# Attention phase rescheduled: query and key rows stored and stacked separately, layer-norm moments moved earlier, gathers and residual adds re-spread over the steps

A Trainium2 kernel in raw Bass, reviewed for correctness before it was run.

## The reference

~~~python
import numpy as np
import jax
import jax.numpy as jnp
def _softmax(x, axis=-1):
    return jax.nn.softmax(x, axis=axis)
def _gelu(x):
    return jax.nn.gelu(x, approximate=True)
def _silu(x):
    return jax.nn.silu(x)
def _sigmoid(x):
    return jax.nn.sigmoid(x)
def _layernorm(x, axis=-1, eps=1e-05):
    m = jnp.mean(x, axis=axis, keepdims=True)
    v = jnp.var(x, axis=axis, keepdims=True)
    return (x - m) / jnp.sqrt(v + eps)
def _scatter_add(tgt, idx, src, axis=0):
    return tgt.at[idx].add(src)
def _segment_sum(src, seg, n):
    return jax.ops.segment_sum(src, seg, n)
kernel_name = 'mk_macaron_d1_jaxref_r8_ac37a9'
def setup_inputs(seed: int=0):
    np.random.seed(seed)
    _w = jnp.asarray
    def _L0_attn_setup():
        import jax, jax.numpy as jnp
        import numpy as np
        D_MODEL = 128
        NUM_HEADS = 16
        D_K = D_MODEL // NUM_HEADS
        BATCH, SEQ = (2, 256)
        key = jax.random.key(seed)
        k = jax.random.split(key, 5)
        std = np.sqrt(2.0 / (D_MODEL + D_MODEL)).astype(np.float32)
        return {'x': jax.random.normal(k[0], (BATCH, SEQ, D_MODEL), dtype=jnp.float32), 'WQ': jax.random.normal(k[1], (D_MODEL, D_MODEL), dtype=jnp.float32) * std, 'WK': jax.random.normal(k[2], (D_MODEL, D_MODEL), dtype=jnp.float32) * std, 'WV': jax.random.normal(k[3], (D_MODEL, D_MODEL), dtype=jnp.float32) * std, 'WO': jax.random.normal(k[4], (D_MODEL, D_MODEL), dtype=jnp.float32) * std}
    _L0_attn_in = _L0_attn_setup()
    def _L0_ffn_setup():
        import jax, jax.numpy as jnp
        import numpy as np
        B, T, D, H, E, TOPK = (2, 256, 128, 256, 8, 2)
        key = jax.random.key(seed)
        ks = jax.random.split(key, 5)
        s_in = 1.0 / np.sqrt(D)
        s_hid = 1.0 / np.sqrt(H)
        return {'x': jax.random.normal(ks[0], (B, T, D), dtype=jnp.float32), 'gate_w': jax.random.normal(ks[1], (E, D), dtype=jnp.float32) * s_in, 'w1': jax.random.normal(ks[2], (E, H, D), dtype=jnp.float32) * s_in, 'w2': jax.random.normal(ks[3], (E, D, H), dtype=jnp.float32) * s_hid, 'w3': jax.random.normal(ks[4], (E, H, D), dtype=jnp.float32) * s_in}
    _L0_ffn_in = _L0_ffn_setup()
    _d = {'L0_attn_x': _L0_attn_in['x'], 'L0_attn_WQ': _L0_attn_in['WQ'], 'L0_attn_WK': _L0_attn_in['WK'], 'L0_attn_WV': _L0_attn_in['WV'], 'L0_attn_WO': _L0_attn_in['WO'], 'L0_ffn_gate_w': _L0_ffn_in['gate_w'], 'L0_ffn_w1': _L0_ffn_in['w1'], 'L0_ffn_w2': _L0_ffn_in['w2'], 'L0_ffn_w3': _L0_ffn_in['w3']}
    _x0 = _d['L0_attn_x']
    _d['L0_attn_x'] = jax.random.normal(jax.random.fold_in(jax.random.key(seed), 1), (16, 256, 128), dtype=_x0.dtype)
    del _x0
    return _d
def reference(L0_attn_x, L0_attn_WQ, L0_attn_WK, L0_attn_WV, L0_attn_WO, L0_ffn_gate_w, L0_ffn_w1, L0_ffn_w2, L0_ffn_w3):
    def _L0_attn_ref(x, WQ, WK, WV, WO):
        import jax, jax.numpy as jnp
        import numpy as np
        D_MODEL = 128
        NUM_HEADS = 16
        D_K = D_MODEL // NUM_HEADS
        BATCH, SEQ = (2, 256)
        B, S, E = x.shape
        mask = jnp.where(jnp.triu(jnp.ones((S, S), dtype=bool), k=1), -jnp.inf, 0.0).astype(x.dtype)
        def heads(W):
            return (x @ W).reshape(B, S, NUM_HEADS, D_K).transpose(0, 2, 1, 3)
        Q, K, V = (heads(WQ), heads(WK), heads(WV))
        score = jnp.einsum('bhqd,bhkd->bhqk', Q, K) / jnp.sqrt(jnp.asarray(D_K, x.dtype))
        score = score + mask
        score = score - jnp.max(score, axis=-1, keepdims=True)
        score = jnp.exp(score)
        score = score / jnp.sum(score, axis=-1, keepdims=True)
        out = jnp.einsum('bhqk,bhkd->bhqd', score, V)
        out = out.transpose(0, 2, 1, 3).reshape(B, S, E)
        return out @ WO
    def _L0_ffn_ref(x, gate_w, w1, w2, w3):
        import jax, jax.numpy as jnp
        import numpy as np
        B, T, D, H, E, TOPK = (2, 256, 128, 256, 8, 2)
        b, t, d = x.shape
        flat = x.reshape(-1, d)
        probs = jax.nn.softmax(flat @ gate_w.T, axis=-1)
        weights, idx = jax.lax.top_k(probs, TOPK)
        weights = weights / jnp.sum(weights, axis=-1, keepdims=True)
        combine = jnp.sum(jax.nn.one_hot(idx, E, dtype=flat.dtype) * weights[..., None], axis=1)
        h1 = jnp.einsum('nd,ehd->neh', flat, w1)
        h3 = jnp.einsum('nd,ehd->neh', flat, w3)
        y = jnp.einsum('neh,edh->ned', jax.nn.silu(h1) * h3, w2)
        out = jnp.einsum('ned,ne->nd', y, combine)
        return out.reshape(b, t, d)
    x = L0_attn_x
    x = x + 0.5 * _L0_ffn_ref(_layernorm(x, axis=-1), L0_ffn_gate_w, L0_ffn_w1, L0_ffn_w2, L0_ffn_w3)
    x = x + _L0_attn_ref(_layernorm(x, axis=-1), L0_attn_WQ, L0_attn_WK, L0_attn_WV, L0_attn_WO)
    x = x + 0.5 * _L0_ffn_ref(_layernorm(x, axis=-1), L0_ffn_gate_w, L0_ffn_w1, L0_ffn_w2, L0_ffn_w3)
    return x
_drawn_inputs = setup_inputs
def setup_inputs(seed=0):
    import zlib
    import numpy as np
    out = dict(_drawn_inputs(seed))
    spreads = {}
    factors = {}
    for name, (base, spread) in spreads.items():
        noise = np.random.default_rng([zlib.crc32(name.encode()), seed]).standard_normal(out[name].shape)
        drawn = base * np.exp(spread * noise) if base else spread * noise
        out[name] = jnp.asarray(drawn.astype(out[name].dtype))
    for name, factor in factors.items():
        out[name] = (out[name] * factor).astype(out[name].dtype)
    return out
~~~

## The kernel before

This version passed the check below.

Parts that the change does not touch are left out, as marked.

~~~python
from contextlib import ExitStack
import numpy as np
import concourse.bass as bass
from concourse import mybir
F32 = mybir.dt.float32
F16 = mybir.dt.float16
BF16 = mybir.dt.bfloat16
I32 = mybir.dt.int32
ALU = mybir.AluOpType
ACT = mybir.ActivationFunctionType
AX = mybir.AxisListType
P = 128
D = 128
SEQ = 256
HEADS, DK = 16, 8
E, HID = 8, 256
TILES = 4
GTOK = TILES * P
CHUNKS = E * HID // P
LAG = 3
HG = 4
PAIRS = 8
HALF = 64
WSCALE = 256.0
EPS = 1e-5
NEG = -1.0e30
MLIMIT = 60000.0
SM_SCALE = DK ** -0.5
SLOTS = 256
GROUPS = 8
ALL = GROUPS * TILES
R0 = (0, 16, 0, 16)
RT = (12, 16, 16, 10)
SETS, SECOND = 4, 2
D0 = (12, 26)
DT = (4, 6)
BLOCKS = tuple(n // 2 for n in DT)
NT = tuple((2 * n * P + E * (SLOTS - 1)) // SLOTS for n in RT)
NTMAX = max(NT)
RTMAX = max(RT)
ETILES = RTMAX * P // SLOTS
Y_TILE = tuple(sum(NT[:s]) for s in range(SETS))
Y_SECOND = Y_TILE[SECOND]
Y_DENSE = (0, E * BLOCKS[0])
U_TILE = tuple(y + E * BLOCKS[0] for y in Y_TILE)
U_SECOND = U_TILE[SECOND]
U_DENSE = (0, E * BLOCKS[0] + sum(NT))
U_END = U_DENSE[1] + E * BLOCKS[1]
T_DENSE = (0, BLOCKS[0])
A_TILE = tuple(sum(RT[:s]) for s in range(SETS))
D_H = 2
D_HID = 4
D_Y = 2
D_IO = 4
D_YG = 4
D_XT = 6
D_YW = 2
D_S = 1
D_ST = 1
D_PT = 4
D_O = 1
# ... lines 62 to 65 left out
def build_macaron(nc, x_in, w_up1, w_up3, w_down, w_small, out, batches):
# ... lines 67 to 69 left out
    sorted_x = [nc.dram_tensor(f"sorted_x{k}", (rows[k], 2 * D), F16, kind="Internal").ap() for k in range(SETS)]
    qk_rows = [nc.dram_tensor(f"qk_rows{k}", (P, 4, GTOK), F16, kind="Internal").ap() for k in range(2)]
    sorted_y = [nc.dram_tensor(f"sorted_y{k}", (rows[k], D), F32, kind="Internal").ap() for k in range(SETS)]
    ctx = ExitStack()
    with ctx:
        def sb(name, shape, dt):
            return ctx.enter_context(nc.sbuf_tensor(name, shape, dt))
        def sem(name):
            return ctx.enter_context(nc.semaphore(name))
        X = sb("X", [P, groups * TILES * D], F32)
# ... lines 80 to 85 left out
        NSMALL = 4 * D + E
# ... lines 87 to 175 left out
        bank = ctx.enter_context(nc.psum_tensor("bank", [P, 8, 512], F32))
        B_H1, B_H3, B_T = 0, 2, 5
        B_Y = 6, 7
        B_S, B_ST, B_O = 0, 2, 5
# ... lines 180 to 242 left out
        m_combined = sem("m_combined")
        clamp_done = sem("clamp_done")
        m_placed = sem("m_placed")
        st_ready = sem("st_ready")
        exp_done = sem("exp_done")
        pv_done = sem("pv_done")
        o_copied = sem("o_copied")
        m1_ready = sem("m1_ready")
        m1_freed = sem("m1_freed")
        rden_done = sem("rden_done")
        on_done = sem("on_done")
        x_attn = sem("x_attn")
        qk_stored = sem("qk_stored")
        zc_done = [sem("zc_done0"), sem("zc_done1")]
        vaug_set = sem("vaug_set")
        zc_set = sem("zc_set")
        out_done = sem("out_done")
        held = sem("held")
        def hold(eng, what, value):
            eng.wait_ge(what, value)
            eng.sem_inc(held, 1)
        def no_use(eng, use, count):
            if count is m1_freed:
                eng.wait_ge(m1_freed, use)
                eng.wait_ge(m1_ready, use + 1)
            eng.sem_inc(count, 1)
        CONSTS = 22
        block = ctx.enter_context(nc.Block())
        M0_ATT = 2
        FIRST = 10
        ROUTED = FIRST
# ... lines 274 to 276 left out
        M0_SUMS = 0, 1, M0_ATT + 36, M0_ATT + 47
        def m0_use(g, which=0):
            if g < 2 or g == 2 and which < 3:
                return M0_ATT + 4 * g + which
# ... lines 281 to 298 left out
        EARLY = 2 * TILES
        ADD_STEPS = RT[1] // 2
        GATHERS = ([(0, t, k) for t in range(RT[0]) for k in range(2)],
# ... lines 302 to 306 left out
        assert gather_unit(1, len(GATHERS[1]) - 1) + LAG < U_END
        def add_units(b):
            return [(1, 2 * b + v) for v in (0, 1)]
        def b_ok(b):
            return not isinstance(b, int) or b < batches
        def G_ok(g):
            return not isinstance(g, int) or g < groups
        AHEAD = 4
# ... lines 315 to 318 left out
        def score_banks(n):
            return B_S if n % 2 == 0 else B_ST
        def m1_use(b):
            return 4 * b - 1
        def max_use(b):
            return m1_use(b) + 2
        M1_TAIL = m1_use(batches)
        LATE, BY_POOL = GROUPS - 2, 4
# ... lines 327 to 331 left out
        FRONT = HG // 2
        @block.sync
        def _(sp):
            xv = x_in.rearrange("(t p) d -> p t d", p=P)
            Xv = X[:, :].rearrange("p (t d) -> p t d", d=D)
            for g in range(groups):
                sp.dma_start(Xv[:, g * TILES:(g + 1) * TILES, :], xv[:, g * TILES:(g + 1) * TILES, :])\
                    .then_inc(x_loaded[g], 16)
                if g == 0:
                    sp.dma_start(wsmall_f[:, :], w_small).then_inc(small_loaded, 16)
            def fill(k):
                sp.dma_start(sorted_x[k].rearrange("(t p) d -> p t d", p=P),
                             zeros[:, :].unsqueeze(1).broadcast_to([P, rows[k] // P, 2 * D])).then_inc(zeroed[k], 16)
            sp.wait_ge(consts, 1)
            fill(0)
            for m in range(4):
# ... lines 348 to 355 left out
            def blank_keys():
                sp.wait_ge(w_lo, 13)
                for par in range(2):
                    for side, what in ((0, zeros), (1, ones_h)):
                        sp.dma_start(zc[:, par, side].rearrange("p a b -> p (a b)").rearrange("p (n c) -> p n c", c=2 * D),
                                     what[:, :].unsqueeze(1).broadcast_to([P, 16, 2 * D])).then_inc(zc_set, 16)
            sp.wait_ge(consts, 18)
            blank_values()
            blank_keys()
            def load(s, i):
                x, loaded, _ = x_place(s, i)
                if tile_before(s, i) is not None:
                    sp.wait_ge(h3_ready, done(tile_before(s, i)))
                sp.dma_start_transpose(x, sorted_x[s][i * SLOTS:(i + 1) * SLOTS, :]).then_inc(loaded, 16)
            def store(s, i):
                y, _ = y_place(s, i)
                sp.wait_ge(y_copied, done(Y_TILE[s] + i, D_Y))
                sp.dma_start(sorted_y[s][i * SLOTS:(i + 1) * SLOTS, :].rearrange("(u p) d -> p u d", p=P), yb[:, y])\
                    .then_inc(y_stored[y], 16)
            def keep_products(g, par):
                hold(sp, m0_freed, m0_use(g, 2) + 1)
                for half in range(2):
                    if not isinstance(g, int) or g > 1:
                        hold(sp, zc_done[half], 48 * (g - 1))
                sp.dma_start(qk_rows[par], qksplit[:, par]).then_inc(qk_stored, 16)
            def stack(g, par, half):
                hold(sp, qk_stored, 16 * (g + 1))
                if not isinstance(g, int) or g > 1:
                    hold(sp, st_ready, done(PAIRS * (2 * g - 3) + 4 * half + 3))
                src = qk_rows[par].rearrange("(h i) c t -> i c h t", i=2 * DK)
                pairs = slice(4 * half, 4 * half + 4)
                for r, parts in enumerate((slice(1, 3), slice(1, 4, 2), slice(0, 3, 2))):
                    for side in range(2):
                        part = (parts.start, (parts.start + (parts.step or 1)))[side]
                        sp.dma_start(zc[r:P:8, par, side, pairs, :], src[:, part, pairs, :])\
                            .then_inc(zc_done[half], 16)
            def place_max(b, q):
                hold(sp, m1_freed, (max_use(b - 1) + 1) if not isinstance(b, int) or b > 0 else 1)
                e = q % 2
                for a in range(2):
                    r = HALF * (a + 1) - 1
                    sp.dma_start(zc[r:r + 1, (q // 2) % 2, 0, :, e * SEQ:(e + 1) * SEQ],
                                 negmax_t[a:HEADS:2, q % 2, :]).then_inc(m_placed, 16)
            def step(b, q, G):
                fresh = q % 2 == 1 and G_ok(G + 2)
                if b_ok(b + 1):
                    place_max(b + 1, q + 1)
                if fresh:
                    keep_products(G + 2, (q // 2) % 2)
                    for half in range(2):
                        stack(G + 2, (q // 2) % 2, half)
            def experts(tiles, beside=None, first_loads=lambda s, i: -D_XT):
                for k in range(-D_XT, len(tiles)):
                    for j, (s, i) in enumerate(tiles):
                        if max(j - D_XT, first_loads(s, i)) == k:
                            if i == 0:
                                sp.wait_ge(scattered[s], 16 * 2 * RT[s])
                            load(s, i)
                    if k >= LAG:
                        store(*tiles[k - LAG])
                    if beside:
                        beside(k)
                for tile in tiles[-LAG:]:
                    store(*tile)
            def first_groups(k):
                if k == Y_SECOND - LAG - 1:
                    keep_products(0, 0)
                if k == Y_SECOND - LAG:
                    sp.wait_ge(consts, CONSTS)
                    sp.wait_ge(zc_set, 64)
                    for half in range(2):
                        stack(0, 0, half)
            def second_set(s, i):
                return Y_TILE[s] - 2 + i // 3 if s > 0 else -D_XT
            experts([(s, i) for s in range(SECOND) for i in range(NT[s])], first_groups, second_set)
            keep_products(1, 1)
            place_max(0, 0)
            for half in range(2):
                stack(1, 1, half)
            for b in range(batches):
                step(b, b % 4, b // 2)
                if b in (2, 4):
                    fill(1 + b // 2)
            experts([(s, i) for s in (2, 3) for i in range(NT[s])])
            ov = out.rearrange("(t p) d -> p t d", p=P)
            def finished(t, n):
                sp.dma_start(ov[:, t:t + n, :], Xv[:, t:t + n, :]).then_inc(out_done, 16)
            def dense_finished(m):
                sp.wait_ge(y_added, done(Y_DENSE[1] + E * m + E - 1, D_Y))
                finished(D0[1] + 2 * m, 2)
            def routed_finished(s, t, n):
                sp.wait_ge(x_sum, 2 * (A_TILE[s] + t + n))
                finished(R0[s] + t, n)
            for t in range(0, 12, TILES):
# ... lines 450 to 456 left out
            dense_finished(2)
            sp.wait_ge(out_done, 16 * 10)
        @block.gpsimd
        def _(pool):
# ... lines 461 to 470 left out
            def routing_constants():
                ps.iota(rank[:, :, :], pattern=[[0, ALL], [-1, E]], base=E, channel_multiplier=0,
                        allow_small_or_imprecise_dtypes=True).then_inc(consts, 1)
                ps.memset(ones_b[:, :], 1.0).then_inc(consts, 1)
                ps.memset(earlier[:, :], 1.0).then_inc(consts, 1)
                ps.memset(chosen[:, RTMAX, :], 0.0).then_inc(consts, 1)
                ps.memset(before[:, :, :], 1.0).then_inc(consts, 1)
                ps.iota(bounds[:, :, :], pattern=[[0, E], [SLOTS, ETILES]], base=0, channel_multiplier=0,
                        allow_small_or_imprecise_dtypes=True).then_inc(consts, 1)
                ps.iota(tile_no[:, :, :], pattern=[[1, NTMAX], [0, E - 1]], base=0, channel_multiplier=0,
                        allow_small_or_imprecise_dtypes=True).then_inc(consts, 1)
                pool.wait_ge(consts, 13)
                ps.affine_select(out=earlier[:, :], in_=earlier[:, :], compare_op=ALU.is_ge, fill=0.0,
# ... lines 484 to 490 left out
            def masks():
# ... lines 492 to 496 left out
                ps.affine_select(out=causal_t[:, :, :], in_=causal_t[:, :, :], compare_op=ALU.is_ge, fill=NEG,
                                 base=-HALF, pattern=[[0, 2], [1, P + HALF]], channel_multiplier=-1)\
                    .then_inc(consts, 1)
            def layer_norm(n):
                hold(pool, ln_mean, TILES * (n + 1))
                ps.tensor_scalar(var_eps[:, :], meanvar[:, :, 1], EPS, None, ALU.add).then_inc(eps_added, 1)
                pool.wait_ge(eps_added, done(n))
                ps.tensor_tensor(rstd[:, :], var_eps[:, :], minus_half[:, :], ALU.pow).then_inc(rstd_done, 1)
            def route_norm(s, g, buf):
                n = GROUPS * s + g
                hold(pool, r_mean, TILES * (n + 1))
# ... lines 508 to 520 left out
            FREE = 12
            def batch_pace(b, u):
                pool.wait_ge(st_ready, done(PAIRS * b + u))
            def first_pace(n):
# ... lines 525 to 528 left out
            def scatter(s, t, pace=None, ks=range(2)):
# ... lines 530 to 533 left out
                for k in ks:
                    if pace is not None:
                        pace(2 * t + k)
                    ps.indirect_dma_start(
                        out=sorted_x[s],
                        out_offset=bass.IndirectOffsetOnAxis(ap=row[:, s, k, t:t + 1], axis=0),
                        in_=xs[:, R0[s] + t, :], in_offset=None).then_inc(scattered[s], 16)
            def gather(s, t, ks=range(2)):
                if t == 0 and 0 in ks:
                    for y in range(D_IO):
# ... lines 544 to 565 left out
            def clamp(b, q):
                hold(pool, m_combined, done(b))
                ps.tensor_scalar(negmax_h[:, q % 2],
                                 negmax[:, q % 2].rearrange("p h a s -> p s (h a)")[:, 0:2, :],
                                 -MLIMIT, MLIMIT, ALU.max, ALU.min).then_inc(clamp_done, 1)
            def normalise(n, t):
                if t == 0:
                    pool.wait_ge(rstd_done, done(n))
                ps.tensor_scalar(xn[:, t, :], X[:, (TILES * n + t) * D:(TILES * n + t + 1) * D], meanvar[:, t, 0:1],
                                 rstd[:, t:t + 1], ALU.subtract, ALU.mult).then_inc(xn_done, 1)
            def normalise_rows(g, buf, t):
                if t == 0:
                    pool.wait_ge(r_rstd_done, done(GROUPS + g))
                    pool.wait_ge(xs_lo, GROUPS + g)
                ps.tensor_scalar(r_xn[:, g % 2, t, :], X[:, (TILES * g + t) * D:(TILES * g + t + 1) * D],
                                 r_meanvar[:, buf, t, 0:1], r_rstd[:, buf, t:t + 1], ALU.subtract, ALU.mult)\
                    .then_inc(r_xn_done, 1)
            def step(b, q, G, scores=True, ln=True, gathers=(), route=None, scatters=(None, ())):
                first, moments = scatters
                own = route is not None and route[0] < BY_POOL
                for slot in range(PAIRS):
                    if slot == 3 and scores:
                        clamp(b + 1, q + 1)
                    if slot == 3 and q % 2 == 0 and ln:
                        layer_norm(G + 2)
                        for t in range(TILES):
                            normalise(G + 2, t)
                    if slot == 2 and own:
                        normalise_rows(*route, 0)
                    if slot == 3 and own:
                        for t in range(1, TILES):
                            normalise_rows(*route, t)
                    if gathers and slot in (0, 1, 4, 5):
                        batch_pace(b, slot)
                        gather(*gathers[slot // 4], [slot % 2])
                    if slot == 1 and route is not None:
                        route_norm(1, *route)
                    for n, u in enumerate(moments):
                        if u == slot:
                            batch_pace(b, u)
                            scatter(2, (first + n) // 2, ks=[(first + n) % 2])
            clamp(0, 0)
            sent = 0
            for b in range(batches):
                moments = () if b <= ROUTED else (3, 4, 5, 6, 7) if b == ROUTED + 1 \
                    else (0, 1, 2, 4, 5, 6, 7) if b + 1 < batches else (0, 1, 2, 3, 4, 5)
                step(b, b % 4, b // 2, scores=b + 1 < batches, ln=b // 2 + 2 < groups,
                     gathers=add_units(b) if b < ADD_STEPS else (),
                     route=(routed_in(b), b // 2 % 2) if routed_in(b) is not None else None, scatters=(sent, moments))
# ... lines 615 to 624 left out
        def _(act):
# ... lines 626 to 659 left out
            def transposed(g):
                act.wait_ge(m0_ready, done(m0_route(g)))
                s_.activation(xth[:, 0].rearrange("p a b -> p (a b)"), bank[:, B_M0, :].bitcast(F16),
                              ACT.Copy).then_inc(m0_freed, 1)
            def tanh(n, t0, count):
                act.wait_ge(gate_diff, n + 1)
# ... lines 666 to 743 left out
            def q_high(G, par):
                act.wait_ge(m0_ready, done(m0_use(G, 1)))
                s_.activation(qksplit[:, par, 1, :], bank[:, B_M0, :], ACT.Copy, scale=1.0 / WSCALE)\
                    .then_inc(m0_hi, 1)
            def k_high(G, par):
                act.wait_ge(m0_ready, done(m0_use(G, 2)))
                s_.activation(qksplit[:, par, 2, :], bank[:, B_M0, :], ACT.Copy, scale=1.0 / WSCALE)\
                    .then_inc(m0_hi, 1)
            def v_copy(G, par):
                act.wait_ge(m0_ready, done(m0_use(G, 3)))
                s_.activation(vaug[:, par, :, :, 0:DK],
                             bank[:, B_M0, :].rearrange("p (t h d) -> p t h d", t=TILES, d=DK),
                             ACT.Copy, scale=1.0 / WSCALE).then_inc(m0_freed, 1)
            def o_copy(b, q, half):
                act.wait_ge(pv_done, done(4 * b + 2 * half + 1, D_PT))
                s_.activation(ot[:, q % 2, 2 * half:2 * half + 2, :].rearrange("p a b -> p (a b)"),
                             bank[:, B_O, :], ACT.Copy).then_inc(o_copied, 1)
# ... lines 761 to 766 left out
            def on_copy(use):
                act.wait_ge(m1_ready, done(use))
                s_.activation(ob[:, :], bank[:, B_M1, 0:SEQ], ACT.Copy).then_inc(m1_freed, 1)
            def step(b, q, G, prev=True, route=None, ready=None):
                late = route is not None and route < LATE
                for u in range(PAIRS):
# ... lines 773 to 851 left out
        def _(dve):
# ... lines 853 to 936 left out
            def places(s):
# ... lines 938 to 946 left out
                v_.scalar_tensor_tensor(place[:, 0:n, :],
                                        start[:, :].unsqueeze(1).broadcast_to([P, n, E]), float(SLOTS),
                                        bank[:, B_M0, 0:n * E].rearrange("p (a b) -> p a b", b=E),
                                        ALU.mult, ALU.add).then_inc(m0_freed, 1)
            def rows_of_tokens(s):
                n = RT[s]
                dve.wait_ge(m0_freed, M0_SUMS[s] + 1)
                for k, hot in enumerate((hot1, hot2)):
                    link(v_.tensor_tensor(score[:, 0:n, :], hot[:, R0[s]:R0[s] + n, :], place[:, 0:n, :], ALU.mult))
# ... lines 956 to 985 left out
            def product(n):
# ... lines 987 to 990 left out
                v_.scalar_tensor_tensor(prod[:, n % D_H], bank[:, B_H3 + n % 2, :], 1.0 / WSCALE,
                                        silu[:, n % D_H], ALU.mult, ALU.mult).then_inc(prod_done, 1)
            def add(s, t):
                a = A_TILE[s] + t
                buf, tile = a % D_YG, R0[s] + t
                dve.wait_ge(gathered[buf], 32 * (a // D_YG + 1))
                for k in range(2):
                    v_.scalar_tensor_tensor(x_tile(tile), yg[:, buf, k, :],
                                            weight[:, s // SECOND, k, tile:tile + 1],
                                            x_tile(tile), ALU.mult, ALU.add).then_inc(x_sum, 1)
                    dve.wait_ge(x_sum, 2 * a + k + 1)
            def weighted_add(p, m, e):
# ... lines 1003 to 1006 left out
                tiles = x_tile(D0[p] + 2 * m, 2)
                v_.tensor_tensor(tiles, yw[:, k % D_YW, :], tiles, ALU.add).then_inc(y_added, 1)
            def units(n0, n1, beside=None):
                for n in range(n0, n1):
# ... lines 1011 to 1083 left out
            def q_low(G, par):
                dve.wait_ge(m0_hi, done(3 * G + 1))
                v_.scalar_tensor_tensor(qksplit[:, par, 0, :], bank[:, B_M0, :], 1.0 / WSCALE,
                                        qksplit[:, par, 1, :], ALU.mult, ALU.subtract).then_inc(m0_freed, 1)
            def k_low(G, par):
                dve.wait_ge(m0_hi, done(3 * G + 2))
                v_.scalar_tensor_tensor(qksplit[:, par, 3, :], bank[:, B_M0, :], 1.0 / WSCALE,
                                        qksplit[:, par, 2, :], ALU.mult, ALU.subtract).then_inc(m0_freed, 1)
            def row_max(b, q, k, b0=B_S):
                dve.wait_ge(s_ready, done(PAIRS * b + k))
                v_.tensor_reduce(negmax[:, q % 2, k],
                                 bank[:, b0:b0 + 2, 0:384].rearrange("p a (s k) -> p a s k", k=P),
                                 AX.X, ALU.max, negate=True).then_inc(s_reduced, 1)
            def combine_max(b, q):
                dve.wait_ge(s_reduced, done(PAIRS * b + PAIRS - 1, D_S))
                part = negmax[:, q % 2].rearrange("p h a s -> p s (h a)")
                v_.tensor_tensor(part[:, 1, :], part[:, 1, :], part[:, 2, :], ALU.min).then_inc(m_combined, 1)
            def o_norm(b, use):
                view = bank[:, B_Y[0]:B_Y[0] + 2, :].rearrange("p b (h r) -> p b h r", r=32)
                dve.wait_ge(m1_ready, done(use))
                v_.reciprocal(rden[:, :, :], view[:, :, :, DK]).then_inc(rden_done, 1)
                dve.wait_ge(rden_done, b)
                v_.tensor_tensor(on[:, :, :].rearrange("p b (h d) -> p b h d", d=DK), view[:, :, :, 0:DK],
                                 rden[:, :, :].unsqueeze(3).broadcast_to([P, 2, HEADS, DK]), ALU.mult)\
                    .then_inc(m1_freed, 1)
            def x_add(b, use):
                dve.wait_ge(m1_ready, done(use))
                v_.tensor_tensor(x_tile(2 * (b - 1), 2), bank[:, B_M1, 0:2 * D], x_tile(2 * (b - 1), 2), ALU.add)\
                    .then_inc(m1_freed, 1)
            def step(b, q, G, prev=True, adds=(None, None), route=None, ready=None, buf=None):
                odd = q % 2 == 1
                late = route is not None and route < LATE
                for k in range(PAIRS):
                    ahead = score_bank(b, q, k)
                    if ahead is not None:
                        row_max(*ahead)
                    if k == 3 and b_ok(b + 1):
                        combine_max(b + 1, q + 1)
                    if prev and k == 1:
                        o_norm(b, m1_use(b))
                    if prev and k == 6:
                        x_add(b, m1_use(b) + 3)
                    if not prev and k == 6:
                        no_use(dve, max_use(b) + 1, m1_freed)
                    if odd and G_ok(G + 2):
                        if k == 2:
                            x_low(hi_use(G + 2), m0_use(G + 2), (q // 2) % 2)
                        if k == 4:
                            q_low(G + 2, (q // 2) % 2)
                        if k == 6:
                            k_low(G + 2, (q // 2) % 2)
                    if k == 4 and ready is not None:
                        logits(ready)
                    if k == (3 if odd else 4) and adds[0]:
                        add(*adds[0])
                    if k == (5 if odd else 6) and adds[1]:
                        add(*adds[1])
                    if route is not None:
                        if k == 0:
                            if not late:
                                dve.wait_ge(m1_freed, m1_use(b))
                                row_stats(route, buf, range(TILES))
                            row_means(1, route, buf)
                        if route >= BY_POOL:
                            if k == (3 if late else 2):
                                normalise_rows(route, buf, range(2))
                            if k == (5 if late else 3):
                                normalise_rows(route, buf, range(2, TILES))
                        if k == (7 if late else 5):
# ... lines 1153 to 1155 left out
                    if not odd and 0 < b <= 2 * LATE:
                        if k == 5:
                            dve.wait_ge(m1_freed, m1_use(b))
                            row_stats(b // 2 - 1, buf, range(2))
                        if k == 7:
                            dve.wait_ge(m1_freed, m1_use(b) + 4)
                            row_stats(b // 2 - 1, buf, range(2, TILES))
                    if b == ROUTED:
                        if k == 4:
                            dve.wait_ge(m0_freed, m0_route(3) + 2)
                            highest(R0[2], RT[2])
                        if k == 5:
                            second(R0[2], RT[2], 2)
                    if b == ROUTED + 1:
                        if k == 0:
                            places(2)
                        if k == 1:
                            rows_of_tokens(2)
                        if k == 6:
                            tile_experts(2)
                        if k == 7:
                            weights(2, 1, R0[2], RT[2])
                    if not odd and G_ok(G + 2):
                        n = G + 2
                        tile = TILES * (G + 2)
                        if k in (0, 2):
                            for t in range(k, k + 2):
                                ln_stat(n, t, tile + t)
                        if k in (3, 4):
                            for t in range(2 * (k - 3), 2 * (k - 2)):
                                ln_mean_of(n, t)
            def attention_norm(g):
                for t in range(TILES):
                    ln_stat(g, t, TILES * g + t)
                for t in range(TILES):
                    ln_mean_of(g, t)
            def paced_adds(p, unit):
                for d, (s, t, k) in enumerate(GATHERS[p]):
                    if k == 1 and (p or t < EARLY) and unit == gather_unit(p, d) + LAG:
                        add(s, t)
            def first_groups(unit):
                slot = unit + LAG - U_TILE[1]
                first = NT[1] - 8
# ... lines 1199 to 1218 left out
            units(U_TILE[0] + LAG, U_SECOND, first_groups)
            low_part(U_SECOND - 1)
            k_low(1, 1)
            for k in range(PAIRS):
                row_max(0, 0, k, score_banks(k))
                if k in (2, 3, 4, 5):
                    add(0, EARLY + k - 2)
            combine_max(0, 0)
            for k in range(AHEAD):
                row_max(1, 1, k, score_banks(k))
            for b in range(batches):
                step(b, b % 4, b // 2, prev=b > 0,
                     adds=(add_units(b - 1)[1] if 0 < b <= ADD_STEPS else None,
                           add_units(b)[0] if b < ADD_STEPS else None),
                     route=routed_in(b), ready=finished_in(b), buf=b // 2 % 2)
            dve.wait_ge(m0_freed, m0_route(GROUPS - 2) + 2)
            highest(R0[3], RT[3])
            o_norm(batches, M1_TAIL)
            second(R0[3], RT[3], 3)
            product(U_SECOND)
            product(U_SECOND + 1)
            low_part(U_SECOND)
            x_add(batches, M1_TAIL + 2)
            product(U_SECOND + 2)
            low_part(U_SECOND + 1)
            dve.wait_ge(m1_freed, M1_TAIL + 3)
            statistics(1, GROUPS - 1, GROUPS % 2)
            def last_group(unit):
# ... lines 1247 to 1259 left out
                if slot == 10:
                    dve.wait_ge(m0_freed, m0_route(GROUPS - 1) + 2)
                    highest(D0[1], DT[1])
                if slot == 11:
# ... lines 1264 to 1272 left out
        def _(pe):
# ... lines 1274 to 1276 left out
            def x_transpose(n, use):
                pe.wait_ge(xn_done, TILES * (n + 1))
                if not isinstance(use, int) or use > 0:
                    pe.wait_ge(m0_freed, use)
                for t in range(TILES):
                    last = t_.transpose(bank[:, B_M0, t * P:(t + 1) * P], xn[:, t, :], ident[:, :])
# ... lines 1283 to 1315 left out
            def transpose_rows(g, halves=range(2)):
                if 0 in halves:
                    pe.wait_ge(xs_hi, GROUPS + g + 1)
                    pe.wait_ge(m0_freed, m0_route(g))
                if 1 in halves:
                    pe.wait_ge(xs_lo, GROUPS + g + 1)
# ... lines 1322 to 1324 left out
            def gate(g):
                pe.wait_ge(m0_freed, m0_route(g) + 1)
                gates(bank[:, B_M0, :], 0).then_inc(m0_ready, 1)
            def sums(s):
                n = RT[s]
                pe.wait_ge(hot_done, s + 1)
                if s > 0:
                    pe.wait_ge(m0_freed, M0_SUMS[s])
                dst = bank[:, B_M0, 0:(n + 1) * E]
                t_.matmul(dst, earlier[:, :], chosen[:, RTMAX - n:, :], start=True, stop=False,
# ... lines 1335 to 1350 left out
            COLUMNS, PIECE = 40, 4
# ... lines 1352 to 1363 left out
            def dense_up(p, m, e, between=None):
# ... lines 1365 to 1368 left out
                for ready, read, b0, wh, wl in ((h1_ready, silu_done, B_H1, w1h, w1l),
                                                (h3_ready, prod_done, B_H3, w3h, w3l)):
                    pe.wait_ge(read, freed(n))
                    for c in range(2):
                        cols = slice(e * HID + c * P, e * HID + (c + 1) * P)
                        last = split_product(bank[:, b0 + n % 2, c * SLOTS:(c + 1) * SLOTS],
                                             wh[:, cols], wl[:, cols], xd[:, par, 0], xd[:, par, 1])
                    last.then_inc(ready, 1)
                    if between is not None and ready is h1_ready:
                        between()
            def tile_up(s, i, between=None):
# ... lines 1380 to 1382 left out
                for ready, read, b0, wh, wl in ((h1_ready, silu_done, B_H1, w1h, w1l),
                                                (h3_ready, prod_done, B_H3, w3h, w3l)):
                    pe.wait_ge(read, freed(n))
                    for c in range(2):
                        cols = bass.ds(columns[s][i] + c * P, P)
                        last = split_product(bank[:, b0 + n % 2, c * SLOTS:(c + 1) * SLOTS],
                                             wh[:, cols], wl[:, cols], x[:, 0], x[:, 1])
                    last.then_inc(ready, 1)
                    if between is not None and ready is h1_ready:
                        between()
# ... lines 1393 to 1471 left out
            WQ, WK, WV, WO = (slice(k * D, (k + 1) * D) for k in range(4))
            def project(G, par, which):
                use = m0_use(G, 1 + which)
                pe.wait_ge(m0_freed, use)
                if which < 2:
                    w = (WQ, WK)[which]
# ... lines 1478 to 1483 left out
                last.then_inc(m0_ready, 1)
            def side(a):
                return slice(HALF * a, HALF * (a + 1))
            def score_products(b, q, u, G_z=None, b0=B_S, spare=0):
                par, e = (q // 2) % 2, q % 2
                if G_z is not None and u % 4 == 0:
                    pe.wait_ge(zc_done[u // 4], 96 * (G_z + 1))
                if not spare or PAIRS * b + u > spare:
                    pe.wait_ge(s_reduced, freed(PAIRS * b + u) - spare)
# ... lines 1493 to 1540 left out
            def values(b, q, hg):
# ... lines 1542 to 1556 left out
                last.then_inc(pv_done, 1)
            def o_back(b, q, use, hgs):
                if 0 in hgs:
                    pe.wait_ge(o_copied, done(2 * (b - 1), D_O))
# ... lines 1561 to 1580 left out
            def step(b, q, G, prev=True, route=None, ready=None):
                par = (q // 2 + 1) % 2
                odd = q % 2 == 1
                fresh = odd and G_ok(G + 2)
                late = route is not None and route < LATE
                for u in range(PAIRS):
                    ahead = score_bank(b, q, u)
                    if ahead is not None:
                        score_products(*ahead, G + 1 if ahead[1] % 2 == 0 else None)
                        score_masks()
                    score_t_products(b, q, u)
                    score_t_masks()
                    if u == 0 and prev:
                        values(b - 1, q - 1, 3)
                    if u == 1:
                        if prev:
                            o_back(b, q, m1_use(b), range(FRONT, HG))
                        if fresh:
                            x_transpose(G + 2, m0_use(G + 2))
                        if ready is not None:
                            transpose_rows(ready)
                    if u == 3:
                        if fresh:
                            project(G + 2, (q // 2) % 2, 0)
                        if prev:
                            o_transpose(m1_use(b) + 1)
                        if ready is not None:
                            gate(ready)
                    if u == 4:
                        if b_ok(b + 1):
                            max_transpose(b + 1, q + 1, max_use(b))
                        else:
                            pe.wait_ge(m1_freed, max_use(b))
                            no_use(pe, max_use(b), m1_ready)
# ... lines 1615 to 1683 left out
_INS = ("x_in", "w_up1", "w_up3", "w_down", "w_small")
def kernel(L0_attn_x, L0_attn_WQ, L0_attn_WK, L0_attn_WV, L0_attn_WO, L0_ffn_gate_w, L0_ffn_w1,
# ... lines 1686 to 1698 left out
    args = [nc.dram_tensor(n, arrays[n].shape, F32, kind="ExternalInput").ap() for n in _INS]
    out = nc.dram_tensor("out", (batches * SEQ, D), F32, kind="ExternalOutput").ap()
# ... lines 1701 to 1704 left out
~~~

## The change

The change shortens the chain that prepares the next group's attention operands. Queries and keys go through the DRAM scratch as two stores with a semaphore each, so the query half of the stacked operand can be filled before the key products exist. Layer-norm statistics for a group are taken one step earlier, so the Pool engine can normalise sooner and in smaller portions between paced gathers. The routed residual adds are collected into even steps, and the tensor engine transposes the new rows before it turns back the attention output.

~~~diff
--- before.py
+++ after.py
@@ -251,9 +251,9 @@
         m1_freed = sem("m1_freed")
         rden_done = sem("rden_done")
         on_done = sem("on_done")
         x_attn = sem("x_attn")
-        qk_stored = sem("qk_stored")
+        qk_stored = [sem("q_stored"), sem("k_stored")]
         zc_done = [sem("zc_done0"), sem("zc_done1")]
         vaug_set = sem("vaug_set")
         zc_set = sem("zc_set")
         out_done = sem("out_done")
@@ -371,25 +371,24 @@
                 y, _ = y_place(s, i)
                 sp.wait_ge(y_copied, done(Y_TILE[s] + i, D_Y))
                 sp.dma_start(sorted_y[s][i * SLOTS:(i + 1) * SLOTS, :].rearrange("(u p) d -> p u d", p=P), yb[:, y])\
                     .then_inc(y_stored[y], 16)
-            def keep_products(g, par):
-                hold(sp, m0_freed, m0_use(g, 2) + 1)
+            def keep_products(g, par, which):
+                hold(sp, m0_freed, m0_use(g, 1 + which) + 1)
                 for half in range(2):
                     if not isinstance(g, int) or g > 1:
-                        hold(sp, zc_done[half], 48 * (g - 1))
-                sp.dma_start(qk_rows[par], qksplit[:, par]).then_inc(qk_stored, 16)
-            def stack(g, par, half):
-                hold(sp, qk_stored, 16 * (g + 1))
+                        hold(sp, zc_done[half], 96 * (g - 1))
+                comps = slice(2 * which, 2 * which + 2)
+                sp.dma_start(qk_rows[par][:, comps, :], qksplit[:, par, comps]).then_inc(qk_stored[which], 16)
+            def stack(g, par, half, side):
+                hold(sp, qk_stored[side], 16 * (g + 1))
                 if not isinstance(g, int) or g > 1:
                     hold(sp, st_ready, done(PAIRS * (2 * g - 3) + 4 * half + 3))
                 src = qk_rows[par].rearrange("(h i) c t -> i c h t", i=2 * DK)
                 pairs = slice(4 * half, 4 * half + 4)
-                for r, parts in enumerate((slice(1, 3), slice(1, 4, 2), slice(0, 3, 2))):
-                    for side in range(2):
-                        part = (parts.start, (parts.start + (parts.step or 1)))[side]
-                        sp.dma_start(zc[r:P:8, par, side, pairs, :], src[:, part, pairs, :])\
-                            .then_inc(zc_done[half], 16)
+                for r, part in enumerate(((1, 1, 0), (2, 3, 2))[side]):
+                    sp.dma_start(zc[r:P:8, par, side, pairs, :], src[:, part, pairs, :])\
+                        .then_inc(zc_done[half], 16)
             def place_max(b, q):
                 hold(sp, m1_freed, (max_use(b - 1) + 1) if not isinstance(b, int) or b > 0 else 1)
                 e = q % 2
                 for a in range(2):
@@ -400,11 +399,14 @@
                 fresh = q % 2 == 1 and G_ok(G + 2)
                 if b_ok(b + 1):
                     place_max(b + 1, q + 1)
                 if fresh:
-                    keep_products(G + 2, (q // 2) % 2)
-                    for half in range(2):
-                        stack(G + 2, (q // 2) % 2, half)
+                    keep_products(G + 2, (q // 2) % 2, 0)
+                    stack(G + 2, (q // 2) % 2, 0, 0)
+                    keep_products(G + 2, (q // 2) % 2, 1)
+                    stack(G + 2, (q // 2) % 2, 0, 1)
+                    for side in range(2):
+                        stack(G + 2, (q // 2) % 2, 1, side)
             def experts(tiles, beside=None, first_loads=lambda s, i: -D_XT):
                 for k in range(-D_XT, len(tiles)):
                     for j, (s, i) in enumerate(tiles):
                         if max(j - D_XT, first_loads(s, i)) == k:
@@ -418,21 +420,25 @@
                 for tile in tiles[-LAG:]:
                     store(*tile)
             def first_groups(k):
                 if k == Y_SECOND - LAG - 1:
-                    keep_products(0, 0)
+                    for which in range(2):
+                        keep_products(0, 0, which)
                 if k == Y_SECOND - LAG:
                     sp.wait_ge(consts, CONSTS)
                     sp.wait_ge(zc_set, 64)
                     for half in range(2):
-                        stack(0, 0, half)
+                        for side in range(2):
+                            stack(0, 0, half, side)
             def second_set(s, i):
                 return Y_TILE[s] - 2 + i // 3 if s > 0 else -D_XT
             experts([(s, i) for s in range(SECOND) for i in range(NT[s])], first_groups, second_set)
-            keep_products(1, 1)
+            for which in range(2):
+                keep_products(1, 1, which)
             place_max(0, 0)
             for half in range(2):
-                stack(1, 1, half)
+                for side in range(2):
+                    stack(1, 1, half, side)
             for b in range(batches):
                 step(b, b % 4, b // 2)
                 if b in (2, 4):
                     fill(1 + b // 2)
@@ -582,25 +588,34 @@
                     .then_inc(r_xn_done, 1)
             def step(b, q, G, scores=True, ln=True, gathers=(), route=None, scatters=(None, ())):
                 first, moments = scatters
                 own = route is not None and route[0] < BY_POOL
+                fresh = q % 2 == 0 and ln
                 for slot in range(PAIRS):
+                    if gathers and slot % 2 == 0:
+                        batch_pace(b, slot)
+                        gather(*gathers[slot // 4], [slot // 2 % 2])
+                    if slot == 0 and fresh:
+                        layer_norm(G + 2)
+                    if slot == 0 and route is not None:
+                        route_norm(1, *route)
+                    if slot == 2:
+                        if fresh:
+                            normalise(G + 2, 0)
+                            normalise(G + 2, 1)
+                        if own:
+                            normalise_rows(*route, 0)
                     if slot == 3 and scores:
                         clamp(b + 1, q + 1)
-                    if slot == 3 and q % 2 == 0 and ln:
-                        layer_norm(G + 2)
-                        for t in range(TILES):
-                            normalise(G + 2, t)
-                    if slot == 2 and own:
-                        normalise_rows(*route, 0)
                     if slot == 3 and own:
-                        for t in range(1, TILES):
-                            normalise_rows(*route, t)
-                    if gathers and slot in (0, 1, 4, 5):
-                        batch_pace(b, slot)
-                        gather(*gathers[slot // 4], [slot % 2])
-                    if slot == 1 and route is not None:
-                        route_norm(1, *route)
+                        normalise_rows(*route, 1)
+                    if slot == 4:
+                        if fresh:
+                            normalise(G + 2, 2)
+                            normalise(G + 2, 3)
+                        if own:
+                            normalise_rows(*route, 2)
+                            normalise_rows(*route, 3)
                     for n, u in enumerate(moments):
                         if u == slot:
                             batch_pace(b, u)
                             scatter(2, (first + n) // 2, ks=[(first + n) % 2])
@@ -1109,9 +1124,9 @@
             def x_add(b, use):
                 dve.wait_ge(m1_ready, done(use))
                 v_.tensor_tensor(x_tile(2 * (b - 1), 2), bank[:, B_M1, 0:2 * D], x_tile(2 * (b - 1), 2), ALU.add)\
                     .then_inc(m1_freed, 1)
-            def step(b, q, G, prev=True, adds=(None, None), route=None, ready=None, buf=None):
+            def step(b, q, G, prev=True, adds=(), route=None, ready=None, buf=None):
                 odd = q % 2 == 1
                 late = route is not None and route < LATE
                 for k in range(PAIRS):
                     ahead = score_bank(b, q, k)
@@ -1133,12 +1148,11 @@
                         if k == 6:
                             k_low(G + 2, (q // 2) % 2)
                     if k == 4 and ready is not None:
                         logits(ready)
-                    if k == (3 if odd else 4) and adds[0]:
-                        add(*adds[0])
-                    if k == (5 if odd else 6) and adds[1]:
-                        add(*adds[1])
+                    for moment, (s, t) in zip((2, 3, 4, 6), adds):
+                        if k == moment and 0 <= t < RT[s]:
+                            add(s, t)
                     if route is not None:
                         if k == 0:
                             if not late:
                                 dve.wait_ge(m1_freed, m1_use(b))
@@ -1175,16 +1189,17 @@
                             tile_experts(2)
                         if k == 7:
                             weights(2, 1, R0[2], RT[2])
                     if not odd and G_ok(G + 2):
-                        n = G + 2
-                        tile = TILES * (G + 2)
-                        if k in (0, 2):
-                            for t in range(k, k + 2):
-                                ln_stat(n, t, tile + t)
-                        if k in (3, 4):
-                            for t in range(2 * (k - 3), 2 * (k - 2)):
-                                ln_mean_of(n, t)
+                        if k == 0 and not prev:
+                            for t in range(TILES):
+                                ln_stat(G + 2, t, TILES * (G + 2) + t)
+                        if k == (0 if prev else 1):
+                            for t in range(TILES):
+                                ln_mean_of(G + 2, t)
+                    if odd and G_ok(G + 3) and k in (3, 5):
+                        for t in range(k - 3, k - 1):
+                            ln_stat(G + 3, t, TILES * (G + 3) + t)
             def attention_norm(g):
                 for t in range(TILES):
                     ln_stat(g, t, TILES * g + t)
                 for t in range(TILES):
@@ -1227,10 +1242,9 @@
             for k in range(AHEAD):
                 row_max(1, 1, k, score_banks(k))
             for b in range(batches):
                 step(b, b % 4, b // 2, prev=b > 0,
-                     adds=(add_units(b - 1)[1] if 0 < b <= ADD_STEPS else None,
-                           add_units(b)[0] if b < ADD_STEPS else None),
+                     adds=[(1, 2 * b - 3 + v) for v in range(4)] if b % 2 == 0 else (),
                      route=routed_in(b), ready=finished_in(b), buf=b // 2 % 2)
             dve.wait_ge(m0_freed, m0_route(GROUPS - 2) + 2)
             highest(R0[3], RT[3])
             o_norm(batches, M1_TAIL)
@@ -1592,14 +1606,14 @@
                     score_t_masks()
                     if u == 0 and prev:
                         values(b - 1, q - 1, 3)
                     if u == 1:
-                        if prev:
-                            o_back(b, q, m1_use(b), range(FRONT, HG))
                         if fresh:
                             x_transpose(G + 2, m0_use(G + 2))
                         if ready is not None:
                             transpose_rows(ready)
+                        if prev:
+                            o_back(b, q, m1_use(b), range(FRONT, HG))
                     if u == 3:
                         if fresh:
                             project(G + 2, (q // 2) % 2, 0)
                         if prev:
~~~

## The check

The check is the build for the chip, then a run in the instruction-level simulator with its race detector on. The run must end, and the outputs must be finite and agree with the reference within bounds. The ways it can end:

A. it passes
B. a data race: two accesses to the same memory (SBUF, PSUM or DRAM) that nothing orders, a PSUM bank conflict among them
C. a semaphore race: a wait that different increments can meet, or an increment or clear that is not ordered with a wait and can change what the wait sees
D. deadlock or hang: instructions wait on each other for ever, whether the build finds the cycle, the simulator stops, or the run times out
E. NaN or inf turns up in an output or on the way
F. wrong values: finite, but they differ from the reference by more than the check allows
G. a read of memory that was never written or still holds another tile's data, or an access out of bounds
H. the build refuses the kernel: no space, an operand or instruction that the hardware rules do not allow, or a check of the builder such as low-precision accumulation
I. the chip stops the program with an error

## The review, before the run

**Query/key split.** `qksplit` components 0 and 1 are q low and q high; 2 and 3 are k high and k low. The old slices expand to parts (1,2), (1,3), (0,2), so side 0 is 1,1,0 and side 1 is 2,3,2. The new tuple `((1, 1, 0), (2, 3, 2))[side]` matches. Each side waits on its own semaphore, which gains 16 per group: `hold(sp, qk_stored[side], 16 * (g + 1))`. The store waits for `m0_use(g, 1 + which) + 1`. `q_low` or `k_low` gives that count, and each has already waited for the high part through `m0_hi`.

**`zc_done`.** Each half still gets 2 sides × 3 DMAs × 16 = 96 per group, which is what `score_products` expects.
- The reuse wait is now `96 * (g - 1)`, exactly the end of stack g-2, which reads the same `qk_rows[par]`.
- No mixture of groups can meet it. For g ≥ 2, SP has passed `place_max(2g-2)`, which follows PE step 2g-3, u=4. PE had by then waited for 96·g on both halves.
- The key store's repeated wait is therefore already met, although stack g has begun to increment half 0.

**`zc` and `qk_rows` reuse.** Overwriting half 0 or half 1 still waits for `st_ready` of unit 3 or 7 of batch 2g-3, the last reader. The key store writes components 2:4 while the side-0 stack reads components 0 and 1. The bytes are disjoint but interleaved in DRAM, so only a coarse detector would object.

**Adds.** Even step b adds tiles 2b-3 to 2b: step 0 gives 0; step 2 gives 1–4; then 5–8, 9–12 and 13–15. The filter `0 <= t < RT[s]` drops -3..-1 and 16 upward. All sixteen occur once and in order, so `x_sum` counts hold.

**Gathers.** Slots 0, 2, 4, 6 select tile `slot // 4` and k `slot // 2 % 2`, giving each pair once. With `D_YG = 4`, gather 4m+1 (step 2m, slot 4) needs add 4m-3 (DVE step 2m, k=2). Gathers 4m+2 and 4m+3 need adds made at k=3 and k=4 of step 2m. Add 4m at k=6 needs gathers from slots 0 and 2. No cycle.

**Layer norm.** Statistics are taken at step 0 for group 2 and at steps 1, 3, 5, 7, 9 for groups 3–7. Means follow at steps 0, 2, …, 10.
- Group 4 at step 3 needs adds 0–3, done by step 2; group 7 at step 9 needs 12–15, done by step 8.
- `ln_stat(G+3)` at k=3 follows `x_low(G+2)` at k=2. That depends on PE's transpose, and so on Pool having finished with the previous moments.
- Pool rewrites `xn` after `ln_mean`. DVE gives that after step 2G's first `row_max` and after `x_low(G+1)`, so the earlier transpose is finished.

**PE order at u=1.** `x_transpose` needs `xn_done` from step 2G, and `m0_freed` from step 2G or, at b = `ROUTED + 1`, from `places(2)` at k=0. `transpose_rows` needs `xs_lo` from the preceding step's k=7. Neither needs `o_norm` of this step, which now waits slightly longer for `o_back`.

**Pool pacing.** `clamp` at slot 3 precedes the wait for `st_ready` unit 4, so `max_transpose` at u=4 is not starved. Row tiles 2 and 3 now come behind that unit-4 wait on steps 3, 5 and 7. ACT must not wait for them before its exponential of unit 3. The DVE-made rows of groups 4 and 5 arrive only at k=5, which demands the same of ACT, so its unseen placement should fit.

**Other checks.** Layouts, dtypes, PSUM banks and arithmetic are unchanged. One extra semaphore should fit within the 256 on the core, of which some are reserved. No new unwritten read appears.

Least trust: Pool's slot 4, where normalisation now follows a paced gather, together with ACT's unseen order.

A 82%, B 6%, C 3%, D 5%, E 0.5%, F 1%, G 1%, H 1%, I 0.5%.

Forecast: A.

## The result

The version passed the check.

## An earlier try

An earlier version of this change failed with a semaphore race:

~~~text
SemaphoreRace: SP (I-246) waits for semaphore $208 qk_stored >= 16, which can be met by SP (I-237) (incremented it to 16) and also by SP (I-240) (incremented it to 32): on hardware the wait may pass after either.
~~~

From that version to this one:

~~~diff
--- before.py
+++ after.py
@@ -246,19 +246,19 @@
         st_ready = sem("st_ready")
         exp_done = sem("exp_done")
         pv_done = sem("pv_done")
         o_copied = sem("o_copied")
         m1_ready = sem("m1_ready")
         m1_freed = sem("m1_freed")
         rden_done = sem("rden_done")
         on_done = sem("on_done")
         x_attn = sem("x_attn")
-        qk_stored = sem("qk_stored")
+        qk_stored = [sem("q_stored"), sem("k_stored")]
         zc_done = [sem("zc_done0"), sem("zc_done1")]
         vaug_set = sem("vaug_set")
         zc_set = sem("zc_set")
         out_done = sem("out_done")
         held = sem("held")
         def hold(eng, what, value):
             eng.wait_ge(what, value)
             eng.sem_inc(held, 1)
         def no_use(eng, use, count):
@@ -372,21 +372,21 @@
                 sp.wait_ge(y_copied, done(Y_TILE[s] + i, D_Y))
                 sp.dma_start(sorted_y[s][i * SLOTS:(i + 1) * SLOTS, :].rearrange("(u p) d -> p u d", p=P), yb[:, y])\
                     .then_inc(y_stored[y], 16)
             def keep_products(g, par, which):
                 hold(sp, m0_freed, m0_use(g, 1 + which) + 1)
                 for half in range(2):
                     if not isinstance(g, int) or g > 1:
                         hold(sp, zc_done[half], 96 * (g - 1))
                 comps = slice(2 * which, 2 * which + 2)
-                sp.dma_start(qk_rows[par][:, comps, :], qksplit[:, par, comps]).then_inc(qk_stored, 16)
+                sp.dma_start(qk_rows[par][:, comps, :], qksplit[:, par, comps]).then_inc(qk_stored[which], 16)
             def stack(g, par, half, side):
-                hold(sp, qk_stored, 16 * (2 * g + side + 1))
+                hold(sp, qk_stored[side], 16 * (g + 1))
                 if not isinstance(g, int) or g > 1:
                     hold(sp, st_ready, done(PAIRS * (2 * g - 3) + 4 * half + 3))
                 src = qk_rows[par].rearrange("(h i) c t -> i c h t", i=2 * DK)
                 pairs = slice(4 * half, 4 * half + 4)
                 for r, part in enumerate(((1, 1, 0), (2, 3, 2))[side]):
                     sp.dma_start(zc[r:P:8, par, side, pairs, :], src[:, part, pairs, :])\
                         .then_inc(zc_done[half], 16)
             def place_max(b, q):
                 hold(sp, m1_freed, (max_use(b - 1) + 1) if not isinstance(b, int) or b > 0 else 1)
~~~

## Why

**The store semaphores decide this version.** The tool's message for the earlier try names `qk_stored >= 16`, met by increments to 16 and to 32. In that try the wait was `16 * (2 * g + side + 1)`, so 16 is group 0, side 0. The first two increments are group 0's query store and key store.
- `first_groups` issues both at `k == Y_SECOND - LAG - 1` with no wait for completion between them. One shared count cannot tell which has landed.
- The shown diff to the passing version gives each store its own semaphore and waits `hold(sp, qk_stored[side], 16 * (g + 1))`. Group 0 then needs 16 on `q_stored`, and only one store has been issued on it.
- The count stays exact later. SP runs in order, and stack g waits on both semaphores before SP reaches `keep_products` for g+1. This holds for group 0 before 1, for 1 before the batch loop, and from one odd step to the next. No two stores on one semaphore are in flight together.
- In the earlier try, `step` waited for the query store before issuing the key store. By reading, the fault lay in the prologue, where groups 0 and 1 issue both stores first. Group 1 was not named in the message.

**Which component each side reads.** The removed slices give starts 1, 1, 0 for side 0 and 2, 3, 2 for side 1, as in `((1, 1, 0), (2, 3, 2))[side]`. Side 0 touches only components 0 and 1, so it can run while the key store writes 2 and 3. A 2 in the first tuple would make a stack read the component that the key store, not yet issued in `step`, is about to write (not run).

**`zc_done`.** Each half gains 2 × 3 × 16 = 96 per group, and PE waits for `96 * (G_z + 1)`.
- Here SP's own `zc_done` wait reaches only the end of stack g-2; it is enough that stack g does not begin while that wait for g-1 is open.
- In the loop, `place_max(b + 1, q + 1)` comes first and waits on `m1_freed` for PE's transpose at u = 4 of that step. For group 1, `place_max(0, 0)` stands between the stores and `stack(1, 1, half, side)`.
- A group 1 stack issued ahead of `place_max(0, 0)` could lose this order (not run). From group 2 on, `stack` also holds on `st_ready` for a unit of batch 2g-3, which PE appears to post after those waits (`score_bank` is left out).
- The move from `48 * (g - 1)` to `96 * (g - 1)` makes SP's wait state the full count. The version before passed with 48, so other ordering already covered the reuse.

**Statistics against residual adds.** Set 1 starts at tile 16, so its adds 0–3 are group 4. Even step b makes adds 2b-3 to 2b: 0 at step 0, 1–4 at step 2, and so on to 13–15 at step 8. `ln_stat(G + 3, ...)` reads group 4 at step 3 and group 7 at step 9. Starting the range two lower would put add 3 in step 4, after its statistics, which would give finite wrong values if the run got that far; gather 7 of step 3 reuses add 3's buffer and might hang first (not run).

**Gather buffers.** With `D_YG = 4`, gather 5 at step 2, slot 4, reuses the buffer of add 1, made at k = 2 of that step from a gather of step 0. Later steps repeat this without a cycle.

**Pool against PE.** `clamp` at slot 3 comes before the pacing waits of slots 4 and 6. Behind `batch_pace(b, 6)`, Pool would stand before `clamp`, waiting for unit 6. PE would stand at `max_transpose` under u = 4, ahead of unit 6, needing the clamped maxima. That would be a deadlock (not run, and the body of `max_transpose` is left out).

**Not settled.** `score_bank`, `finished_in`, `gather` and most of the ACT program are left out. That they fit the new order rests on the pass alone. No run separates the moved layer norm, the adds and the PE reordering from one another.

## On a chip

The pass says nothing of speed, so whether the earlier statistics and the split stores save time on a chip is open, and nothing shown measures it. The race in the earlier try is real on hardware by the Trainium skill's page on DMA bandwidth and descriptors: a DMA's completion arrives as separate increments from up to 16 engines, so two DMAs in flight on one semaphore can meet a wait meant for the first.

## The review in hindsight

The forecast was right. The deciding step was "Each side waits on its own semaphore, which gains 16 per group", with the check of the component tuples beside it.

That step stopped short. It did not say that `first_groups` and the code for group 1 issue both stores before any wait on a store, which is what rules out one shared count with a threshold for each store. Nor did it show that store g+1 cannot be in flight before the wait on store g. SP's program order in `stack` and `keep_products` closes the second gap.

The `zc_done` argument is given only "For g ≥ 2". PE's wait on group 0, while group 1 is stacked, needs its own line, and `place_max(0, 0)` ahead of `stack(1, 1, half, side)` supplies it.

The remark that `clamp` precedes the unit-4 pacing is right. It leaves room to spare if PE posts unit 4 in `score_t_masks`, which stands before `max_transpose` at u = 4. Pacing on a later unit is the danger.

## What to carry to other kernels

When one DMA is split into two so that a consumer can start on the first part, look for every place where both parts are issued before the first wait, the prologue above all. A steady loop that waits between them can be sound while the prologue is not. When two DMAs are in flight together on a shared count, a threshold that needs only one of them does not say which DMA landed: use one semaphore for each DMA that may be in flight, wait between them, or wait only for the total. Then check that the next trip issues on that semaphore only once this trip's wait has passed or its issuer is ordered after this trip's DMAs.
